# A change to a kernel

A Trainium2 kernel in Tile for eight cores. Each change is traced through the code before it is run; then its result is given, and at the end why.

## The reference

~~~python
import numpy as np
import jax
import jax.numpy as jnp
def _softmax(x, axis=-1):
    return jax.nn.softmax(x, axis=axis)
def _gelu(x):
    return jax.nn.gelu(x, approximate=True)
def _silu(x):
    return jax.nn.silu(x)
def _sigmoid(x):
    return jax.nn.sigmoid(x)
def _layernorm(x, axis=-1, eps=1e-05):
    m = jnp.mean(x, axis=axis, keepdims=True)
    v = jnp.var(x, axis=axis, keepdims=True)
    return (x - m) / jnp.sqrt(v + eps)
def _scatter_add(tgt, idx, src, axis=0):
    return tgt.at[idx].add(src)
def _segment_sum(src, seg, n):
    return jax.ops.segment_sum(src, seg, n)
kernel_name = 'mk_seq_preln_d1_jaxref_r8_a25577'
def setup_float32(seed: int=0):
    np.random.seed(seed)
    _w = jnp.asarray
    def _L0_attn_setup():
        import jax, jax.numpy as jnp
        import numpy as np
        import math
        D_MODEL = 256
        N_HEADS = 16
        D_HEAD = 128
        BATCH = 2
        SEQ = 256
        key = jax.random.key(0)
        ks = jax.random.split(key, 5)
        std = 0.02
        x = jax.random.normal(ks[0], (BATCH, SEQ, D_MODEL), dtype=jnp.float32)
        W_Q = std * jax.random.normal(ks[1], (N_HEADS, D_HEAD, D_MODEL), dtype=jnp.float32)
        W_K = std * jax.random.normal(ks[2], (N_HEADS, D_HEAD, D_MODEL), dtype=jnp.float32)
        W_V = std * jax.random.normal(ks[3], (N_HEADS, D_HEAD, D_MODEL), dtype=jnp.float32)
        W_O = std * jax.random.normal(ks[4], (N_HEADS, D_MODEL, D_HEAD), dtype=jnp.float32)
        return {'x': x, 'W_Q': W_Q, 'W_K': W_K, 'W_V': W_V, 'W_O': W_O}
    _L0_attn_in = _L0_attn_setup()
    def _L0_ffn_setup():
        import jax, jax.numpy as jnp
        import numpy as np
        LN_EPS = 1e-05
        Q_EPS = 1e-05
        def ternary_quantize(w):
            scale = jnp.mean(jnp.abs(w))
            return jnp.clip(jnp.round(w / (scale + Q_EPS)), -1.0, 1.0)
        def layernorm(x, gamma, beta):
            mu = jnp.mean(x, axis=-1, keepdims=True)
            var = jnp.mean(jnp.square(x - mu), axis=-1, keepdims=True)
            return (x - mu) * jax.lax.rsqrt(var + LN_EPS) * gamma + beta
        key = jax.random.key(0)
        k_x, k_w = jax.random.split(key)
        B, S, D_IN, D_OUT = (4, 256, 256, 256)
        x = jax.random.normal(k_x, (B, S, D_IN), dtype=jnp.float32)
        std = np.sqrt(2.0 / D_OUT).astype(np.float32)
        weight = jax.random.normal(k_w, (D_OUT, D_IN), dtype=jnp.float32) * std
        bias = jnp.zeros((D_OUT,), dtype=jnp.float32)
        ln_gamma = jnp.ones((D_IN,), dtype=jnp.float32)
        ln_beta = jnp.zeros((D_IN,), dtype=jnp.float32)
        return {'x': x, 'weight': weight, 'bias': bias, 'ln_gamma': ln_gamma, 'ln_beta': ln_beta}
    _L0_ffn_in = _L0_ffn_setup()
    _d = {'L0_attn_x': _L0_attn_in['x'], 'L0_attn_W_Q': _L0_attn_in['W_Q'], 'L0_attn_W_K': _L0_attn_in['W_K'], 'L0_attn_W_V': _L0_attn_in['W_V'], 'L0_attn_W_O': _L0_attn_in['W_O'], 'L0_ffn_weight': _L0_ffn_in['weight'], 'L0_ffn_bias': _L0_ffn_in['bias'], 'L0_ffn_ln_gamma': _L0_ffn_in['ln_gamma'], 'L0_ffn_ln_beta': _L0_ffn_in['ln_beta']}
    _x0 = _d['L0_attn_x']
    _d['L0_attn_x'] = jax.random.normal(jax.random.fold_in(jax.random.key(0), 1), (2, 1024, 256), dtype=_x0.dtype)
    del _x0
    return _d
def reference_float32(L0_attn_x, L0_attn_W_Q, L0_attn_W_K, L0_attn_W_V, L0_attn_W_O, L0_ffn_weight, L0_ffn_bias, L0_ffn_ln_gamma, L0_ffn_ln_beta):
    def _L0_attn_ref(x, W_Q, W_K, W_V, W_O):
        import jax, jax.numpy as jnp
        import numpy as np
        import math
        D_MODEL = 256
        N_HEADS = 16
        D_HEAD = 128
        BATCH = 2
        SEQ = 256
        d_head = W_Q.shape[1]
        seq_len = x.shape[1]
        scale = 1.0 / math.sqrt(d_head)
        q = jnp.einsum('bsd,hed->bhse', x, W_Q)
        k = jnp.einsum('bsd,hed->bhse', x, W_K)
        v = jnp.einsum('bsd,hed->bhse', x, W_V)
        scores = jnp.einsum('bhse,bhme->bhsm', q, k) * scale
        causal = jnp.triu(jnp.ones((seq_len, seq_len), dtype=bool), k=1)
        scores = jnp.where(causal, jnp.float32(-1000000000.0), scores)
        pattern = jax.nn.softmax(scores, axis=-1)
        z = jnp.einsum('bhsm,bhme->bhse', pattern, v)
        out = jnp.einsum('bhse,hde->bsd', z, W_O)
        return out
    def _L0_ffn_ref(x, weight, bias, ln_gamma, ln_beta):
        import jax, jax.numpy as jnp
        import numpy as np
        LN_EPS = 1e-05
        Q_EPS = 1e-05
        def ternary_quantize(w):
            scale = jnp.mean(jnp.abs(w))
            return jnp.clip(jnp.round(w / (scale + Q_EPS)), -1.0, 1.0)
        def layernorm(x, gamma, beta):
            mu = jnp.mean(x, axis=-1, keepdims=True)
            var = jnp.mean(jnp.square(x - mu), axis=-1, keepdims=True)
            return (x - mu) * jax.lax.rsqrt(var + LN_EPS) * gamma + beta
        xn = layernorm(x, ln_gamma, ln_beta)
        w_q = ternary_quantize(weight)
        return jnp.einsum('bsi,oi->bso', xn, w_q) + bias
    x = L0_attn_x
    x = x + _L0_attn_ref(_layernorm(x, axis=-1), L0_attn_W_Q, L0_attn_W_K, L0_attn_W_V, L0_attn_W_O)
    x = x + _L0_ffn_ref(_layernorm(x, axis=-1), L0_ffn_weight, L0_ffn_bias, L0_ffn_ln_gamma, L0_ffn_ln_beta)
    return x
_drawn_inputs = setup_float32
def setup_float32(seed=0):
    import zlib
    import numpy as np
    out = dict(_drawn_inputs(seed))
    spreads = {'L0_ffn_bias': (0.0, 0.8), 'L0_ffn_ln_gamma': (1.0, 0.2), 'L0_ffn_ln_beta': (0.0, 0.1)}
    factors = {'L0_attn_W_Q': 8.0, 'L0_attn_W_K': 8.0}
    for name, (base, spread) in spreads.items():
        noise = np.random.default_rng([zlib.crc32(name.encode()), seed]).standard_normal(out[name].shape)
        drawn = base * np.exp(spread * noise) if base else spread * noise
        out[name] = jnp.asarray(drawn.astype(out[name].dtype))
    for name, factor in factors.items():
        out[name] = (out[name] * factor).astype(out[name].dtype)
    return out
def setup_inputs():
    return {k: jnp.asarray(v).astype(jnp.bfloat16) for k, v in setup_float32(0).items()}
def reference(**inputs):
    out = reference_float32(**{k: v.astype(jnp.float32) for k, v in inputs.items()})
    return jax.tree.map(lambda v: v.astype(jnp.bfloat16), out)
~~~

## The kernel

This version passes the check below.

~~~python
import concourse.bass as bass
import concourse.tile as tile
from concourse import mybir
from concourse.masks import make_identity
ACT = mybir.ActivationFunctionType
ALU = mybir.AluOpType
AX = mybir.AxisListType
ET = mybir.EngineType
BF = mybir.dt.bfloat16
F32 = mybir.dt.float32
SCALE = 128.0 ** -0.5
GROUPS = [list(range(8))]
VS = 130
GUARD = 2.0 ** -47
CH = {
    "H": (512, 512, [(0,), (1,), (2,), (3,), (4,), (5, 7), (6,)]),
    "M": (256, 256, [(0, 1), (2, 3)]),
    "L": (0, 256, [(0, 1)]),
}
class Op:
    def __init__(self, name, engs, deps, prio, fn, acq=None, rel=None, lat=200, ready=0.0):
        self.name, self.engs, self.deps, self.prio, self.fn = name, engs, [d for d in deps if d], prio, fn
        self.acq, self.rel, self.lat, self.ready = acq, rel, lat, ready
        self.done = None
class Plan:
    def __init__(self, slots):
        self.ops, self.free = [], dict(slots)
    def op(self, *a, **k):
        o = Op(*a, **k)
        self.ops.append(o)
        return o
    def run(self):
        todo = sorted(self.ops, key=lambda o: o.prio)
        busy, events, t = {}, [], 0.0
        while todo:
            started = True
            while started:
                started = False
                for o in todo:
                    if o.ready > t or any(d.done is None or d.done > t for d in o.deps):
                        continue
                    if o.acq and self.free[o.acq] == 0:
                        continue
                    engs = [(d, e) for e, d in o.engs.items() if busy.get(e, 0.0) <= t]
                    if not engs:
                        continue
                    dur, e = min(engs)
                    busy[e] = t + dur
                    o.done = t + dur + o.lat
                    if o.acq:
                        self.free[o.acq] -= 1
                    if o.rel:
                        events.append((o.done, o.rel))
                    o.fn(e)
                    todo.remove(o)
                    started = True
                    break
            later = [v for v in busy.values() if v > t] + [v for v, _ in events if v > t]
            later += [o.ready for o in todo if o.ready > t]
            later += [o.done for o in self.ops if o.done is not None and o.done > t]
            assert later or not todo, [o.name for o in todo]
            if not later:
                break
            t = min(later)
            for ev in [v for v in events if v[0] <= t]:
                self.free[ev[1]] += 1
                events.remove(ev)
        return t
def input_shard_spec():
    return {}
def kernel(tc, ins, outs):
    nc = tc.nc
    out = outs[0]
    pid = nc.partition_id()
    with tc.sbuf_pool(name="keep", bufs=1) as kp:
        flag = kp.tile([1, 1], mybir.dt.int32, name="flag")
        attend(tc, ins, out, pid, flag)
        unsafe = nc.values_load(flag[0:1, 0:1], min_val=0, max_val=1)
    with tc.If(unsafe != 0):
        exact(tc, ins, out)
def attend(tc, ins, out, pid, flag):
    nc = tc.nc
    x = ins["L0_attn_x"]
    wq, wk, wv, wo = (ins["L0_attn_" + n] for n in ("W_Q", "W_K", "W_V", "W_O"))
    wf = ins["L0_ffn_weight"]
    b = pid % 2
    g = pid // 2
    with (
        tc.sbuf_pool(name="const", bufs=1) as cp,
        tc.sbuf_pool(name="work", bufs=2) as wp,
        tc.sbuf_pool(name="pt", bufs=40) as pp,
        tc.psum_pool(name="ps_s", bufs=3) as pss,
        tc.psum_pool(name="ps_z", bufs=2) as psz,
        tc.psum_pool(name="ps_m", bufs=3) as psm,
        tc.manual_schedule(engines={ET.PE, ET.Activation, ET.DVE, ET.Pool, ET.SP}),
    ):
        nc.scalar.preload_act_table_set("natural_log_exp_and_others")
        xs = cp.tile([128, 8, 256], BF, name="xs")
        xr = x[:, :, :].rearrange("b (t p) d -> p (b t) d", p=128)
        def load_x(eng, i):
            eng.dma_start(out=xs[:, 2 * i:2 * i + 2, :], in_=xr[:, bass.ds(b * 8 + 2 * i, 2), :])
        wn = {n: cp.tile([128, 4, 256], BF, name="wn_" + n) for n in "kqv"}
        won = cp.tile([128, 4, 2, 128], BF, name="won")
        def load_w(eng, n, w):
            eng.dma_start(out=wn[n][:], in_=w[bass.ds(g * 4, 4), :, :].rearrange("h e d -> e h d"))
        load_x(nc.sync, 0)
        load_x(nc.scalar, 1)
        load_w(nc.sync, "k", wk)
        load_x(nc.scalar, 2)
        load_x(nc.sync, 3)
        load_w(nc.scalar, "q", wq)
        load_w(nc.sync, "v", wv)
        nc.sync.dma_start(out=won[:], in_=wo[bass.ds(g * 4, 4), :, :].rearrange("h (m p) e -> p h m e", p=128))
        wfn = cp.tile([128, 2, 256], BF, name="wfn")
        nc.sync.dma_start(out=wfn[:], in_=wf[:, :].rearrange("(m p) i -> p m i", p=128))
        gam = cp.tile([128, 2], BF, name="gam")
        bet = cp.tile([128, 2], BF, name="bet")
        bia = cp.tile([1, 256], BF, name="bia")
        nc.sync.dma_start(out=gam[:], in_=ins["L0_ffn_ln_gamma"][:].rearrange("(m p) -> p m", p=128))
        nc.sync.dma_start(out=bet[:], in_=ins["L0_ffn_ln_beta"][:].rearrange("(m p) -> p m", p=128))
        nc.sync.dma_start(out=bia[:], in_=ins["L0_ffn_bias"][:].unsqueeze(0))
        xown = {}
        for c, (t0, n, _) in CH.items():
            T = n // 8
            xown[c] = cp.tile([2 * T, 256], BF, name="xown" + c)
            for bb in range(2):
                nc.sync.dma_start(out=xown[c][bb * T:(bb + 1) * T, :], in_=x[bb, bass.ds(pid * T + t0, T), :])
        dum = cp.tile([128, 512], BF, name="dum")
        nc.vector.memset(dum[:], 0.0)
        eps = cp.tile([128, 1], F32, name="eps")
        nc.vector.memset(eps[:], 1e-5)
        ident = cp.tile([128, 128], BF, name="ident")
        make_identity(nc, ident[:])
        ones = cp.tile([128, 128], BF, name="ones")
        nc.gpsimd.memset(ones[:], 1.0)
        ones32 = cp.tile([128, 128], F32, name="ones32")
        nc.gpsimd.memset(ones32[:], 1.0)
        va = cp.tile([128, 8, 4, VS], BF, name="va")
        nc.gpsimd.memset(va[:, :, :, 128:129], GUARD)
        wT = {n: cp.tile([128, 2, 4, 128], BF, name="wT_" + n) for n in "kqv"}
        woT = cp.tile([128, 4, 2, 128], BF, name="woT")
        xnT = cp.tile([128, 2, 1024], BF, name="xnT")
        kT = cp.tile([128, 4, 1024], BF, name="kT")
        qT = cp.tile([128, 4, 1024], BF, name="qT")
        zT = cp.tile([128, 4, 1024], BF, name="zT")
        xoT = {c: cp.tile([128, 2, CH[c][1] // 4], BF, name="xoT" + c) for c in CH}
        send = {c: cp.tile([128, 8, 2, CH[c][1] // 8], BF, name="send" + c) for c in CH}
        recv = {c: cp.tile([128, 2, 8, CH[c][1] // 8], BF, name="recv" + c) for c in CH}
        every = {c: cp.tile([CH[c][1] // 4, 8, 256], BF, name="every" + c) for c in CH}
        wqT = cp.tile([128, 2, 256], BF, name="wqT")
        wgT = cp.tile([128, 2, 256], BF, name="wgT")
        bias_bc = cp.tile([128, 256], F32, name="bias_bc")
        nws_bc = cp.tile([128, 256], F32, name="nws_bc")
        thr = cp.tile([128, 2], F32, name="thr")
        plan = Plan({"mm": 3, "s": 3, "z": 2})
        T = {}
        def mm(shape, dt=F32):
            return psm.tile(shape, dt, name="mm", tag="mm")
        def copy(e, o, i):
            (nc.vector.tensor_copy if e == "D" else nc.scalar.copy)(o, i)
        PC = 0.53
        def pe(name, cols, deps, prio, fn, acq=None, ready=0.0, n=1):
            return plan.op(name, {"P": cols * PC + 20}, deps, prio, lambda e: fn(), acq=acq, ready=ready, lat=215)
        def evac(name, cols, deps, prio, fn, rel="mm", two=False, only=None):
            d = {"D": (cols / (2 if two else 1) + 64) / 0.96, "A": (cols + 62) / 1.2}
            return plan.op(name, {k: v for k, v in d.items() if only is None or k in only}, deps, prio, fn,
                           rel=rel, lat=165)
        def dve(name, dur, deps, prio, fn, **k):
            return plan.op(name, {"D": dur}, deps, prio, lambda e: fn(), lat=150, **k)
        def act(name, dur, deps, prio, fn, **k):
            return plan.op(name, {"A": dur}, deps, prio, lambda e: fn(), lat=175, **k)
        def pool(name, dur, deps, prio, fn, **k):
            return plan.op(name, {"O": dur}, deps, prio, lambda e: fn(), lat=k.pop("lat", 150), **k)
        def dummies():
            for _ in range(2):
                d = mm([128, 512])
                for _ in range(4):
                    nc.tensor.matmul(d[:], dum[:, 0:128], dum[:], start=True, stop=True)
        pe("dummies", 6400, [], 0, dummies)
        def w_transpose(n, prio, ready):
            def f():
                T["w", n] = mm([128, 8, 128], BF)
                for d in range(2):
                    for h in range(4):
                        nc.tensor.transpose(T["w", n][:, d * 4 + h, :], wn[n][:, h, d * 128:(d + 1) * 128], ident[:])
            o = pe("wt" + n, 1100, [], prio, f, acq="mm", ready=ready)
            return evac("wte" + n, 1024, [o], prio + 1,
                        lambda e: copy(e, wT[n][:].rearrange("p d h e -> p (d h) e"), T["w", n][:]), two=True)
        def wo_transpose(prio, ready):
            def f():
                T["wo"] = mm([128, 8, 128], BF)
                for h in range(4):
                    for m in range(2):
                        nc.tensor.transpose(T["wo"][:, h * 2 + m, :], won[:, h, m, :], ident[:])
            o = pe("wto", 1100, [], prio, f, acq="mm", ready=ready)
            def ev(e):
                d = woT[:].rearrange("p h m e -> p (h m) e")
                if e == "D":
                    nc.vector.tensor_scalar(d, T["wo"][:], GUARD, None, ALU.mult)
                else:
                    nc.scalar.mul(d, T["wo"][:], GUARD)
            return evac("wtoe", 1024, [o], prio + 1, ev, two=True)
        def ln_pair(i, prio, ready):
            st = wp.tile([128, 2, 6], F32, name="st", bufs=4)
            mv = wp.tile([128, 2, 2], F32, name="mv", bufs=4)
            rs = wp.tile([128, 2], F32, name="rs", bufs=4)
            xn = wp.tile([128, 2, 256], BF, name="xn", bufs=4)
            nb = wp.tile([128, 1], F32, name="nb", bufs=4)
            def f_st():
                for j in range(2):
                    nc.vector.bn_stats(st[:, j, :], xs[:, 2 * i + j, :])
            def f_ag():
                for j in range(2):
                    nc.vector.bn_aggr(mv[:, j, :], st[:, j, :])
            a = dve(f"st{i}", 670, [], prio, f_st, ready=ready)
            a = dve(f"ag{i}", 150, [a], prio, f_ag)
            a = act(f"ln{i}", 188, [a], prio, lambda: nc.scalar.activation(rs[:], mv[:, :, 1], ACT.Ln, bias=eps[:]))
            a = act(f"ex{i}", 95, [a], prio, lambda: nc.scalar.activation(rs[:], rs[:], ACT.Exp, scale=-0.5))
            c = dve(f"nb{i}", 70, [a], prio, lambda: nc.vector.scalar_tensor_tensor(
                nb[:], mv[:, 0, 0:1], -1.0, rs[:, 0:1], ALU.mult, ALU.mult))
            x1 = dve(f"xn{i}1", 256, [a], prio, lambda: nc.vector.tensor_scalar(
                xn[:, 1, :], xs[:, 2 * i + 1, :], mv[:, 1, 0:1], rs[:, 1:2], ALU.subtract, ALU.mult))
            x0 = act(f"xn{i}0", 493, [c], prio, lambda: nc.scalar.activation(
                xn[:, 0, :], xs[:, 2 * i, :], ACT.Identity, bias=nb[:], scale=rs[:, 0:1]))
            def f_t():
                T["x", i] = mm([128, 2, 2, 128], BF)
                for j in (1, 0):
                    for d in range(2):
                        nc.tensor.transpose(T["x", i][:, d, j, :], xn[:, j, d * 128:(d + 1) * 128], ident[:])
            o = pe(f"xt{i}", 600, [x0, x1], prio, f_t, acq="mm")
            return evac(f"xte{i}", 512, [o], prio, lambda e: copy(
                e, xnT[:, :, i * 256:(i + 1) * 256].rearrange("p d (j t) -> p d j t", j=2), T["x", i][:]), two=True)
        def proj(n, h, hf, deps, prio):
            dst = kT if n == "k" else qT
            def f():
                T[n, h, hf] = mm([128, 512])
                for d in range(2):
                    nc.tensor.matmul(T[n, h, hf][:], wT[n][:, d, h, :], xnT[:, d, hf * 512:(hf + 1) * 512],
                                     start=(d == 0), stop=(d == 1))
            o = pe(f"proj{n}{h}{hf}", 1024, deps, prio, f, acq="mm")
            return evac(f"proje{n}{h}{hf}", 512, [o], prio,
                        lambda e: copy(e, dst[:, h, hf * 512:(hf + 1) * 512], T[n, h, hf][:]))
        def vproj(t, deps, prio):
            def f():
                T["v", t] = mm([128, 4, 128])
                for d in range(2):
                    nc.tensor.matmul(T["v", t][:].rearrange("p h e -> p (h e)"), xnT[:, d, t * 128:(t + 1) * 128],
                                     wT["v"][:, d, :, :].rearrange("p h e -> p (h e)"),
                                     start=(d == 0), stop=(d == 1))
            o = pe(f"v{t}", 1024, deps, prio, f, acq="mm")
            return evac(f"ve{t}", 512, [o], prio, lambda e: copy(e, va[:, t, :, 0:128], T["v", t][:]))
        loc, pdone = {}, {}
        def scores(h, c, i, deps, prio):
            t0, nq, groups = CH[c]
            ms = groups[i]
            cols, col, diag = [], 0, []
            for m in ms:
                q0 = max(t0, m * 128)
                cols.append((m, col, q0, t0 + nq - q0))
                if m * 128 >= t0:
                    diag.append(col)
                col += t0 + nq - q0
            def f():
                s = T["s", h, c, i] = pss.tile([128, 512], F32, name="s")
                p = T["p", h, c, i] = pp.tile([128, 768], BF, name="p")
                for m, co, q0, n in cols:
                    loc[h, c, m] = (p, co, q0)
                    nc.tensor.matmul(s[:, co:co + n], kT[:, h, m * 128:(m + 1) * 128],
                                     qT[:, h, q0:q0 + n], start=True, stop=True)
            def f_e():
                nc.scalar.activation(T["p", h, c, i][:, 0:col], T["s", h, c, i][:, 0:col], ACT.Exp, scale=SCALE)
            def f_m():
                p = T["p", h, c, i]
                k = len(diag)
                st = diag[1] - diag[0] if k > 1 else 128
                ap = p[:, diag[0]:diag[0] + k * st].rearrange("p (k n) -> p k n", k=k)[:, :, 0:128]
                nc.gpsimd.affine_select(ap, ap, pattern=[[0, k], [1, 128]], compare_op=ALU.is_ge,
                                        fill=0.0, base=0, channel_multiplier=-1)
            o = pe(f"s{h}{c}{i}", col, deps, prio, f, acq="s")
            o = plan.op(f"e{h}{c}{i}", {"A": (col + 62) / 1.2}, [o], prio, lambda e: f_e(), rel="s", lat=175)
            if diag:
                o = pool(f"m{h}{c}{i}", 350 if len(diag) > 1 else 245, [o], prio, f_m)
            for m in ms:
                pdone[h, c, m] = o
        def pv(h, c, jj, deps, prio):
            j0 = CH[c][0] // 128 + jj * 2
            def f():
                zp = T["z", h, c, jj] = psz.tile([128, 2, 256], F32, name="zp")
                for k in range(2):
                    j = j0 + k
                    for m in range(j + 1):
                        p, col, q0 = loc[h, c, m]
                        o = col + j * 128 - q0
                        nc.tensor.matmul(zp[:, k, 0:129], p[:, o:o + 128], va[:, m, h, 0:129],
                                         start=(m == 0), stop=(m == j))
            r = wp.tile([128, 2], F32, name="r", bufs=16)
            z = wp.tile([128, 2, 128], BF, name="z", bufs=16)
            def f_z(e):
                zp = T["z", h, c, jj]
                if e == "D":
                    nc.vector.tensor_tensor(z[:], zp[:, :, 0:128], r[:].unsqueeze(2).to_broadcast([128, 2, 128]),
                                            ALU.mult)
                else:
                    for k in range(2):
                        nc.scalar.activation(z[:, k, :], zp[:, k, 0:128], ACT.Copy, scale=r[:, k:k + 1])
            def f_t():
                pt = T["zt", h, c, jj] = mm([128, 256], BF)
                for k in range(2):
                    nc.tensor.transpose(pt[:, k * 128:(k + 1) * 128], z[:, k, :], ident[:])
            ms = range(j0 + 2)
            o = pe(f"pv{h}{c}{jj}", 131 * (2 * j0 + 3), deps + [pdone[h, c, m] for m in ms], prio, f, acq="z")
            rc = dve(f"rc{h}{c}{jj}", 77, [o], prio, lambda: nc.vector.reciprocal(r[:], T["z", h, c, jj][:, :, 128]))
            o = plan.op(f"zn{h}{c}{jj}", {"D": 335, "A": 520}, [rc], prio, f_z, rel="z", lat=170)
            o = pe(f"zt{h}{c}{jj}", 256, [o], prio - 1, f_t, acq="mm")
            t0 = CH[c][0] + jj * 256
            return evac(f"zte{h}{c}{jj}", 256, [o], prio - 1,
                        lambda e: copy(e, zT[:, h, t0:t0 + 256], T["zt", h, c, jj][:]), two=True)
        def oproj(c, m, zdeps, prio):
            t0, n, _ = CH[c]
            def part(hs):
                def f():
                    if hs[0] == 0:
                        T["o", c, m] = mm([128, 8, n // 8])
                    for h in hs:
                        nc.tensor.matmul(T["o", c, m][:].rearrange("p s t -> p (s t)"), woT[:, h, m, :],
                                         zT[:, h, t0:t0 + n], start=(h == 0), stop=(h == 3))
                return f
            groups = [(0, 1, 2, 3)] if c == "H" else [(0, 1, 2), (3,)]
            o = None
            for gr in groups:
                o = pe(f"o{c}{m}{gr[0]}", n * len(gr), [o] + [d for h in gr for d in zdeps[h]], prio, part(gr),
                       acq="mm" if gr[0] == 0 else None)
            return evac(f"oe{c}{m}", n, [o], prio, lambda e: copy(e, send[c][:, :, m, :], T["o", c, m][:]))
        def ffn_prep(prio, ready):
            wab = wp.tile([128, 1], F32, name="wab", bufs=1)
            up = wp.tile([128, 512], BF, name="up", bufs=1)
            dn = wp.tile([128, 512], BF, name="dn", bufs=1)
            gamf = wp.tile([128, 2], F32, name="gamf", bufs=1)
            betb = wp.tile([128, 2, 128], BF, name="betb", bufs=1)
            a = dve("wab", 602, [], prio, lambda: nc.vector.tensor_reduce(
                wab[:], wfn[:].rearrange("p m i -> p (m i)"), AX.X, ALU.add, apply_absolute_value=True), ready=ready)
            def f1():
                T["f1"] = mm([128, 1])
                nc.tensor.matmul(T["f1"][:], ones32[:], wab[:], start=True, stop=True)
            a = pe("f1", 200, [a], prio, f1, acq="mm")
            def thr_():
                nc.vector.tensor_scalar(thr[:, 0:1], T["f1"][:], 0.5 / 65536, 0.5e-5, ALU.mult, ALU.add)
                nc.vector.tensor_scalar(thr[:, 1:2], T["f1"][:], -0.5 / 65536, -0.5e-5, ALU.mult, ALU.add)
            a = dve("thr", 140, [a], prio, thr_, rel="mm")
            def f2():
                T["f2"] = mm([128, 2, 2, 128], BF)
                for i in range(2):
                    for m in range(2):
                        nc.tensor.transpose(T["f2"][:, i, m, :], wfn[:, m, i * 128:(i + 1) * 128], ident[:])
            t = pe("f2", 600, [a], prio, f2, acq="mm")
            def tern():
                pf = T["f2"][:].rearrange("p i m o -> p (i m o)")
                nc.vector.tensor_scalar(up[:], pf, thr[:, 0:1], None, ALU.is_gt)
                nc.vector.tensor_scalar(dn[:], pf, thr[:, 1:2], None, ALU.is_lt)
            a = dve("tern", 800, [t], prio, tern, rel="mm")
            a = pool("wqT", 1217, [a], prio, lambda: nc.gpsimd.tensor_tensor(
                wqT[:].rearrange("p i o -> p (i o)"), up[:], dn[:], ALU.subtract))
            k = pool("gamf", 125, [], prio, lambda: nc.gpsimd.tensor_copy(gamf[:], gam[:]), ready=ready + 500)
            w = [pool(f"wg{i}", 894, [a, k], prio, lambda i=i: nc.gpsimd.tensor_scalar(
                wgT[:, i, :], wqT[:, i, :], gamf[:, i:i + 1], None, ALU.mult)) for i in range(2)]
            k = pool("betb", 340, [], prio, lambda: nc.gpsimd.tensor_copy(
                betb[:], bet[:].unsqueeze(2).to_broadcast([128, 2, 128])), ready=ready + 1000)
            def f3():
                psb = T["f3"] = mm([128, 2, 256])
                for i in range(2):
                    nc.tensor.matmul(psb[:, 0, :], betb[:, i, :], wqT[:, i, :], start=(i == 0), stop=False)
                nc.tensor.matmul(psb[:, 0, :], ones[0:1, :], bia[:], start=False, stop=True)
                for i in range(2):
                    nc.tensor.matmul(psb[:, 1, :], ones[:], wgT[:, i, :], start=(i == 0), stop=(i == 1))
            a = pe("f3", 1500, [k] + w, prio, f3, acq="mm")
            a1 = dve("bias", 330, [a], prio, lambda: nc.vector.tensor_copy(bias_bc[:], T["f3"][:, 0, :]))
            a2 = dve("nws", 330, [a, a1], prio, lambda: nc.vector.tensor_scalar(
                nws_bc[:], T["f3"][:, 1, :], -1.0, None, ALU.mult), rel="mm")
            return [a1, a2] + w
        def xown_transpose(c, prio, ready):
            n = CH[c][1] // 4
            def f():
                T["xo", c] = mm([128, 2, n], BF)
                for m in range(2):
                    nc.tensor.transpose(T["xo", c][:, m, :], xown[c][:, m * 128:(m + 1) * 128], ident[0:n, 0:n])
            o = pe("xo" + c, 2 * n + 250, [], prio, f, acq="mm", ready=ready)
            return evac("xoe" + c, 2 * n, [o], prio, lambda e: copy(e, xoT[c][:], T["xo", c][:]), two=True)
        def exchange1(c, deps, prio):
            def f():
                with tc.collective(replica_groups=GROUPS, shared_outs=[recv[c][:]], sems=1, stream="a" + c) as cc:
                    (s,) = cc.sems
                    inc = cc.remote_dma_broadcast_einops(recv[c][:], send[c][:], remote_sem=s,
                                                         rearrange="R P S m t -> S P m R t")
                    cc.wait_inc(s, inc, acquire=[recv[c][:]])
            return pool("x1" + c, 100, deps, prio, f, lat=2500)
        def tail(c, deps, prio):
            n = CH[c][1] // 4
            rv = recv[c][:].rearrange("p m (g b) t -> p g m (b t)", b=2)
            slots = [xoT[c][:]] + [rv[:, gg] for gg in range(4)]
            def f_px():
                px = T["px", c] = psz.tile([n, 2, 128], F32, name="zp")
                for m in range(2):
                    for k, sl in enumerate(slots):
                        nc.tensor.matmul(px[:, m, :], sl[:, m], ident[:], start=(k == 0), stop=(k == 4))
            def f_py():
                py = T["py", c] = mm([n, 256])
                for m in range(2):
                    for k, sl in enumerate(slots):
                        nc.tensor.matmul(py[:], sl[:, m], wgT[:, m, :], start=(m + k == 0), stop=(m == 1 and k == 4))
            st = wp.tile([n, 6], F32, name="st2" + c)
            mv = wp.tile([n, 2], F32, name="mv2" + c)
            rs = wp.tile([n, 1], F32, name="rs2" + c)
            rb = wp.tile([n, 256], F32, name="rb" + c)
            t = wp.tile([n, 256], F32, name="t" + c)
            y = wp.tile([n, 256], BF, name="y" + c)
            flat = lambda: T["px", c][:].rearrange("p m o -> p (m o)")
            a = pe("px" + c, 1400, deps, prio, f_px, acq="z")
            k = pe("py" + c, 2600, deps, prio + 1, f_py, acq="mm")
            s1 = dve("bn" + c, 335, [a], prio, lambda: nc.vector.bn_stats(st[:], flat()))
            s2 = dve("ba" + c, 75, [s1], prio, lambda: nc.vector.bn_aggr(mv[:], st[:]))
            l1 = act("ln" + c, 188, [s2], prio, lambda: nc.scalar.activation(
                rs[:], mv[:, 1:2], ACT.Ln, bias=eps[0:n, :]))
            l2 = act("ex" + c, 95, [l1], prio, lambda: nc.scalar.activation(rs[:], rs[:], ACT.Exp, scale=-0.5))
            d = dve("rb" + c, 335, [a], prio + 1, lambda: nc.vector.tensor_tensor(
                rb[:], flat(), bias_bc[0:n, :], ALU.add), rel="z")
            e = dve("t" + c, 395, [k, s2], prio, lambda: nc.vector.scalar_tensor_tensor(
                t[:], nws_bc[0:n, :], mv[:, 0:1], T["py", c][:], ALU.mult, ALU.add), rel="mm")
            f = dve("y" + c, 395, [e, d, l2], prio, lambda: nc.vector.scalar_tensor_tensor(
                y[:], t[:], rs[:], rb[:], ALU.mult, ALU.add))
            def f_x():
                t0, nn, _ = CH[c]
                tt = nn // 8
                with tc.collective(replica_groups=GROUPS, shared_outs=[every[c][:]], sems=1, stream="g" + c) as cc:
                    (s,) = cc.sems
                    inc = cc.remote_dma_broadcast_einops(every[c][:], y[:], remote_sem=s, repeat="R p f -> S p R f")
                    cc.wait_inc(s, inc, acquire=[every[c][:]])
            o = pool("x2" + c, 100, [f], prio, f_x, lat=2800)
            def f_s(bb):
                t0, nn, _ = CH[c]
                tt = nn // 8
                eng = nc.sync if bb == 0 or c != "L" else nc.scalar
                eng.dma_start(out=out[bb, t0:t0 + nn, :].rearrange("(s t) f -> t s f", t=tt),
                              in_=every[c][bb * tt:(bb + 1) * tt, :, :])
            def f_c():
                if c == "H":
                    T["bad"] = mm([1, 8])
                nc.tensor.matmul(T["bad"][:], ones[0:n, 0:1], every[c][:, :, 0], start=(c == "H"), stop=(c == "L"))
            checks.append(plan.op("chk" + c, {"P": 60}, [o] + checks, prio, lambda e: f_c(), lat=215))
            for bb in range(2):
                plan.op(f"st{c}{bb}", {"A" if bb and c == "L" else "SP": 400}, [o], prio, lambda e, bb=bb: f_s(bb))
        R0 = 3600.0
        kx = [ln_pair(i, 10 + i, R0 + 400 * i) for i in range(2)]
        wk_e = w_transpose("k", 15, R0 + 1200)
        kx += [ln_pair(i, 20 + i, R0 + 1200 + 400 * (i - 1)) for i in range(2, 4)]
        wq_e = w_transpose("q", 30, R0 + 2800)
        wv_e = w_transpose("v", 60, R0 + 3600)
        K = {(0, 0): proj("k", 0, 0, [wk_e] + kx[:2], 32)}
        K[0, 1] = proj("k", 0, 1, [wk_e] + kx[2:], 33)
        Q = {(0, 1): proj("q", 0, 1, [wq_e] + kx[2:], 34)}
        kdep = lambda h, c, i: [Q[h, 1 if c == "H" else 0]] + [K[h, hf] for hf in {m // 4 for m in CH[c][2][i]}]
        ve = [vproj(t, [wv_e, kx[t // 2]], 140 + t) for t in range(8)]
        wo_e = wo_transpose(360, R0 + 5000)
        Z = {}
        for h in range(4):
            base = 100 * (h + 1)
            for i in range(7):
                scores(h, "H", i, kdep(h, "H", i), base + i)
            if h < 3:
                for hf in range(2):
                    K[h + 1, hf] = proj("k", h + 1, hf, [wk_e] + kx[2 * hf:2 * hf + 2], base + 30 + hf)
                Q[h + 1, 1] = proj("q", h + 1, 1, [wq_e] + kx[2:], base + 32)
            for jj in range(2):
                Z[h, "H", jj] = pv(h, "H", jj, ve[:6 + 2 * jj], base + 50 + 2 * jj)
            Q[h, 0] = proj("q", h, 0, [wq_e] + kx[:2], base + 60)
        fp = ffn_prep(290, R0 + 5500)
        xo = {c: xown_transpose(c, 390, R0 + 9000) for c in CH}
        for h in range(4):
            for c, base in (("M", 500), ("L", 600)):
                for i in range(len(CH[c][2])):
                    scores(h, c, i, kdep(h, c, i), base + 10 * h + i)
                Z[h, c, 0] = pv(h, c, 0, ve[:4 if c == "M" else 2], base + 10 * h + 5)
        checks = []
        for c, prio in (("H", 470), ("M", 570), ("L", 670)):
            zd = {h: [Z[h, c, jj] for jj in range(2 if c == "H" else 1)] for h in range(4)}
            oe = [oproj(c, m, zd, prio + m) for m in range(2)]
            xe = exchange1(c, oe, prio)
            tail(c, [xe, xo[c]] + fp, prio + 110 if c != "L" else prio)
        finite = wp.tile([1, 8], F32, name="finite")
        def f_flag():
            nc.vector.tensor_scalar(finite[:], T["bad"][:], 0.0, 0.0, ALU.mult, ALU.not_equal)
            nc.vector.tensor_reduce(flag[:], finite[:], AX.X, ALU.max)
        dve("flag", 300, checks[-1:], 700, f_flag)
        plan.run()
def exact(tc, ins, out):
    nc = tc.nc
    x = ins["L0_attn_x"]
    with (
        tc.sbuf_pool(name="xc", bufs=1) as cp,
        tc.sbuf_pool(name="xw", bufs=2) as wp,
        tc.psum_pool(name="xps", bufs=2) as pss,
        tc.psum_pool(name="xpt", bufs=2) as pst,
        tc.psum_pool(name="xpm", bufs=2) as psm,
    ):
        ident = cp.tile([128, 128], BF, name="xident")
        make_identity(nc, ident[:])
        eps = cp.tile([128, 1], F32, name="xeps")
        nc.vector.memset(eps[:], 1e-5)
        ones = cp.tile([128, 128], F32, name="xones")
        nc.vector.memset(ones[:], 1.0)
        one = cp.tile([1, 128], BF, name="xone")
        nc.vector.memset(one[:], 1.0)
        acc = cp.tile([128, 16, 256], F32, name="xacc")
        xnT = cp.tile([128, 2, 2048], BF, name="xxnT")
        def normalise(src, dst):
            st = wp.tile([128, 6], F32, name="xst")
            mv = wp.tile([128, 2], F32, name="xmv")
            rs = wp.tile([128, 1], F32, name="xrs")
            nc.vector.bn_stats(st[:], src)
            nc.vector.bn_aggr(mv[:], st[:])
            nc.scalar.activation(rs[:], mv[:, 1:2], ACT.Ln, bias=eps[:])
            nc.scalar.activation(rs[:], rs[:], ACT.Exp, scale=-0.5)
            nc.vector.tensor_scalar(dst, src, mv[:, 0:1], rs[:], ALU.subtract, ALU.mult)
        def transposed(dst, srcs):
            pt = pst.tile([128, len(srcs), 128], BF, name="xpt")
            for k, sc in enumerate(srcs):
                nc.tensor.transpose(pt[:, k, :], sc, ident[:])
            nc.vector.tensor_copy(dst, pt[:])
        xs = cp.tile([128, 16, 256], BF, name="xxs")
        nc.sync.dma_start(out=xs[:], in_=x[:, :, :].rearrange("b (t p) d -> p (b t) d", p=128))
        for t in range(16):
            nc.vector.tensor_copy(acc[:, t, :], xs[:, t, :])
            xn = wp.tile([128, 2, 128], BF, name="xxn")
            normalise(xs[:, t, :], xn[:].rearrange("p a c -> p (a c)"))
            transposed(xnT[:, :, t * 128:(t + 1) * 128], [xn[:, 0, :], xn[:, 1, :]])
        with tc.For_i(0, 16) as h:
            w = wp.tile([128, 3, 256], BF, name="xwq")
            for i, n in enumerate("KQV"):
                nc.sync.dma_start(out=w[:, i:i + 1, :],
                                  in_=ins["L0_attn_W_" + n][bass.ds(h, 1), :, :].rearrange("h e d -> e h d"))
            wo = wp.tile([128, 2, 128], BF, name="xwo")
            nc.sync.dma_start(out=wo[:], in_=ins["L0_attn_W_O"][bass.ds(h, 1), :, :].rearrange(
                "h (m p) e -> p (h m) e", p=128))
            wT = wp.tile([128, 3, 2, 128], BF, name="xwT")
            for i in range(3):
                transposed(wT[:, i], [w[:, i, 0:128], w[:, i, 128:256]])
            woT = wp.tile([128, 2, 128], BF, name="xwoT")
            transposed(woT[:], [wo[:, 0, :], wo[:, 1, :]])
            for b in range(2):
                kq = wp.tile([128, 2, 1024], BF, name="xkq")
                for i in range(2):
                    for f in range(2):
                        pm = psm.tile([128, 512], F32, name="xpm")
                        for d in range(2):
                            c0 = b * 1024 + f * 512
                            nc.tensor.matmul(pm[:], wT[:, i, d, :], xnT[:, d, c0:c0 + 512], start=(d == 0), stop=(d == 1))
                        nc.vector.tensor_copy(kq[:, i, f * 512:(f + 1) * 512], pm[:])
                v = wp.tile([128, 8, 128], BF, name="xv")
                for t in range(8):
                    pm = psm.tile([128, 512], F32, name="xpm")
                    for d in range(2):
                        c0 = b * 1024 + t * 128
                        nc.tensor.matmul(pm[:, 0:128], xnT[:, d, c0:c0 + 128], wT[:, 2, d, :], start=(d == 0), stop=(d == 1))
                    nc.vector.tensor_copy(v[:, t, :], pm[:, 0:128])
                for j in range(8):
                    n = (j + 1) * 128
                    ps = pss.tile([128, 1024], F32, name="xs")
                    for c0 in range(0, n, 512):
                        c1 = min(n, c0 + 512)
                        nc.tensor.matmul(ps[:, c0:c1], kq[:, 1, j * 128:n], kq[:, 0, c0:c1], start=True, stop=True)
                    s = wp.tile([128, 1024], F32, name="xsm")
                    nc.vector.tensor_scalar(s[:, 0:n], ps[:, 0:n], SCALE, None, ALU.mult)
                    nc.gpsimd.affine_select(s[:, n - 128:n], s[:, n - 128:n], pattern=[[-1, 128]], compare_op=ALU.is_ge,
                                            fill=-1e9, base=0, channel_multiplier=1)
                    mx = wp.tile([128, 1], F32, name="xmx")
                    nc.vector.tensor_reduce(mx[:], s[:, 0:n], AX.X, ALU.max)
                    nc.vector.tensor_scalar(mx[:], mx[:], -1.0, None, ALU.mult)
                    p = wp.tile([128, 1024], BF, name="xp")
                    l = wp.tile([128, 1], F32, name="xl")
                    nc.scalar.activation(p[:, 0:n], s[:, 0:n], ACT.Exp, bias=mx[:], accum_out=l[:])
                    nc.vector.reciprocal(l[:], l[:])
                    pT = wp.tile([128, 8, 128], BF, name="xpT")
                    transposed(pT[:, 0:j + 1], [p[:, m * 128:(m + 1) * 128] for m in range(j + 1)])
                    pm = psm.tile([128, 512], F32, name="xpm")
                    for m in range(j + 1):
                        nc.tensor.matmul(pm[:, 0:128], pT[:, m, :], v[:, m, :], start=(m == 0), stop=(m == j))
                    z = wp.tile([128, 128], BF, name="xz")
                    nc.vector.tensor_scalar(z[:], pm[:, 0:128], l[:], None, ALU.mult)
                    zT = wp.tile([128, 1, 128], BF, name="xzT")
                    transposed(zT[:], [z[:]])
                    pm = psm.tile([128, 512], F32, name="xpm")
                    nc.tensor.matmul(pm[:, 0:256], zT[:, 0, :], woT[:].rearrange("p m e -> p (m e)"), start=True, stop=True)
                    nc.vector.tensor_tensor(acc[:, b * 8 + j, :], acc[:, b * 8 + j, :], pm[:, 0:256], ALU.add)
        wfn = wp.tile([128, 2, 256], BF, name="xwfn")
        nc.sync.dma_start(out=wfn[:], in_=ins["L0_ffn_weight"][:, :].rearrange("(m p) i -> p m i", p=128))
        gam = wp.tile([128, 2], BF, name="xgam")
        bet = wp.tile([128, 2], BF, name="xbet")
        gamf = wp.tile([128, 2], F32, name="xgamf")
        betf = wp.tile([128, 2], F32, name="xbetf")
        bia = wp.tile([1, 256], BF, name="xbia")
        nc.sync.dma_start(out=gam[:], in_=ins["L0_ffn_ln_gamma"][:].rearrange("(m p) -> p m", p=128))
        nc.sync.dma_start(out=bet[:], in_=ins["L0_ffn_ln_beta"][:].rearrange("(m p) -> p m", p=128))
        nc.sync.dma_start(out=bia[:], in_=ins["L0_ffn_bias"][:].unsqueeze(0))
        nc.vector.tensor_copy(gamf[:], gam[:])
        nc.vector.tensor_copy(betf[:], bet[:])
        wab = wp.tile([128, 1], F32, name="xwab")
        nc.vector.tensor_reduce(wab[:], wfn[:].rearrange("p m i -> p (m i)"), AX.X, ALU.add, apply_absolute_value=True)
        pm = psm.tile([128, 512], F32, name="xpm")
        nc.tensor.matmul(pm[:, 0:1], ones[:], wab[:], start=True, stop=True)
        thr = wp.tile([128, 2], F32, name="xthr")
        nc.vector.tensor_scalar(thr[:, 0:1], pm[:, 0:1], 0.5 / 65536, 0.5e-5, ALU.mult, ALU.add)
        nc.vector.tensor_scalar(thr[:, 1:2], pm[:, 0:1], -0.5 / 65536, -0.5e-5, ALU.mult, ALU.add)
        up = wp.tile([128, 2, 256], BF, name="xup")
        dn = wp.tile([128, 2, 256], BF, name="xdn")
        nc.vector.tensor_scalar(up[:], wfn[:], thr[:, 0:1], None, ALU.is_gt)
        nc.vector.tensor_scalar(dn[:], wfn[:], thr[:, 1:2], None, ALU.is_lt)
        nc.vector.tensor_tensor(up[:], up[:], dn[:], ALU.subtract)
        wqT = wp.tile([128, 2, 2, 128], BF, name="xwqT")
        for i in range(2):
            transposed(wqT[:, i], [up[:, m, i * 128:(i + 1) * 128] for m in range(2)])
        for t in range(16):
            xn = wp.tile([128, 2, 128], BF, name="xxn")
            normalise(acc[:, t, :], xn[:].rearrange("p a c -> p (a c)"))
            pt = pst.tile([128, 2, 128], BF, name="xpt")
            yT = wp.tile([128, 2, 128], BF, name="xyT")
            for i in range(2):
                nc.tensor.transpose(pt[:, i, :], xn[:, i, :], ident[:])
                nc.vector.tensor_scalar(yT[:, i, :], pt[:, i, :], gamf[:, i:i + 1], betf[:, i:i + 1], ALU.mult, ALU.add)
            pm = psm.tile([128, 512], F32, name="xpm")
            for i in range(2):
                nc.tensor.matmul(pm[:, 0:256], yT[:, i, :], wqT[:, i].rearrange("p m o -> p (m o)"),
                                 start=(i == 0), stop=False)
            nc.tensor.matmul(pm[:, 0:256], one[:], bia[:], start=False, stop=True)
            y = wp.tile([128, 256], BF, name="xy")
            nc.vector.tensor_tensor(y[:], acc[:, t, :], pm[:, 0:256], ALU.add)
            nc.sync.dma_start(out=out[t // 8, (t % 8) * 128:(t % 8 + 1) * 128, :], in_=y[:])
~~~

## The check

Each version is built for the chip and then run in the instruction-level simulator with its race detector on. The run must end, and the outputs must be finite and agree with the reference within bounds. A version can fail by a data race, a semaphore race, a deadlock, NaN or inf, wrong values, a read of memory that it has not written, or a refusal by the build. The simulator fills memory that was never written with NaN and refuses most reads of bytes that still belong to an earlier tile. Tile gives a tile its slot at its first write; tiles of one tag take their slots in the order in which the code first writes them, while other ready work may be reordered; a deadlock over slots is found when the kernel is built. The race detector takes semaphore waits and drains, with what follows from them, as order. Queue order serves between TensorE's matmuls and transposes, except in the row-tile case below; on another engine it does not order a compute instruction's write after an earlier compute instruction's read, whatever the distance. It also counts as data races, when nothing orders them, two engines on one PSUM bank and 32-partition quadrant, reads included; two matmuls from different row tiles of one tiling mode into one bank and quadrant; and two Pool instructions in which different Q7 cores both read or both write the same 16 partitions, the cores being counted from each operand's start partition. A wait on an engine's compute instruction covers its earlier compute instructions. Most reads of SBUF or PSUM bytes last written under another tensor's name are refused, padding included.

## Change 1, to the kernel above

~~~diff
--- before.py
+++ after.py
@@ -136,7 +136,7 @@
         ones32 = cp.tile([128, 128], F32, name="ones32")
         nc.gpsimd.memset(ones32[:], 1.0)
         va = cp.tile([128, 8, 4, VS], BF, name="va")
-        nc.gpsimd.memset(va[:, :, :, 128:129], GUARD)
+        nc.gpsimd.memset(va[:, :, :, 128:129], 0.0)
         wT = {n: cp.tile([128, 2, 4, 128], BF, name="wT_" + n) for n in "kqv"}
         woT = cp.tile([128, 4, 2, 128], BF, name="woT")
         xnT = cp.tile([128, 2, 1024], BF, name="xnT")
~~~

### Trace

1. The diff has one hunk. It alters the value in `nc.gpsimd.memset(va[:, :, :, 128:129], ...)` from `GUARD`, which is 2^-47, to 0.0. It touches tile `va`, [128, 8, 4, 130] bf16, column 128 of each of the 32 (t, h) groups. No shape, tag, bank, semaphore or index changes.

2. Legality and order. The instruction is the same Pool memset on the same SBUF bytes; 0.0 is representable in bf16. Column 129 stays unwritten, and the reader `va[:, m, h, 0:129]` stops at column 128. The writers `ve{t}` cover columns 0:128. The set of written bytes and the dependences are as before. No race, space or uninitialised-read fault arises here.

3. What column 128 is for. In `pv`, `nc.tensor.matmul(zp[:, k, 0:129], p[:, o:o + 128], va[:, m, h, 0:129], start=(m == 0), stop=(m == j))` gives columns 0..127 as the sum over keys of p·v, and column 128 as the sum over keys of p·va[.., 128]. Formerly this was l·2^-47, with l the softmax denominator. Now every product is p·0.

4. First trip: h=0, c="H", jj=0, so j0=4. For k=0, j=4 and m runs 0..4: five products of finite p with 0 give exactly 0.0. For k=1, j=5 gives six zero terms, again 0.0. A middle trip, h=2, "M", j0=2: three and four terms, 0.0. Last, h=3, "L", j0=0: one and two terms, 0.0. An infinite p would give NaN instead, so no value of p makes the column a positive number.

5. Next reader: `nc.vector.reciprocal(r[:], T["z", h, c, jj][:, :, 128])`. Is anything added to the denominator before this? `rc` depends directly on the `pv` op, and no line between them writes zp. The reciprocal is of exact zero, so all 256 entries of `r` become inf. This holds for each of the 16 `rc` operations, on every core.

6. Then `f_z` multiplies zp columns 0:128 by `r`, on either engine, into bf16 `z`: ±inf wherever the weighted sum is nonzero, NaN where it is zero. `woT` still carries `GUARD`, but a finite scale cannot undo inf. `oproj` sums products of infinities with weights of mixed sign over 128 rows and four heads, which gives NaN. `send`, `recv`, `px` and `py` carry that, and `bn_stats` through `y` produce NaN, which reaches `every` and the stores to `out`.

7. Could the fallback conceal this? `chk` sums `every[:, :, 0]` into `T["bad"]`, so NaN lands there. `f_flag` forms bad·0.0 and compares `not_equal` with 0.0; NaN·0 is NaN, which is unequal to zero, giving 1. The max reduction writes 1 into the int32 `flag`, `values_load` reads 1, and `tc.If(unsafe != 0)` enters `exact`.

8. Does `exact` depend on `va`? It does not: it builds its own `v`, takes l from `accum_out` after subtracting the maximum, and writes all 16 row tiles of `out` (t=0: batch 0 rows 0..127; t=8: batch 1 rows 0..127; t=15: batch 1 rows 896..1023). Its denominator is at least about 1, so its values are finite. The final contents of `out` could therefore be correct.

9. That leaves whether inf during the main path itself counts. The failure kinds include NaN or inf, and the fast path makes inf at the first `rc`, long before the branch, then stores NaN to the output tensor. The fallback repairs the final output only; it does not remove the infinities made on the way. How the Vector engine's reciprocal treats an exact zero the Trainium skill does not say; ordinary fp32 arithmetic gives inf, and any finite stand-in would multiply a softmax that has lost its denominator.

10. Weighing. No ordering, space or legality fault was found. The certain event on every schedule is a reciprocal of zero in the first finished `pv` group, giving inf and then NaN through the exchanges. The one route to a pass is the `exact` branch overwriting `out`, with non-finite intermediate values tolerated. The forecast is non-finite values met first, with that fallback as the remaining doubt.

Verdict before the run: it produces NaN or inf (chance of passing: 14 in 100).

### Result

The version produced NaN or inf.

~~~text
concourse.bass_interp.WorkerFailure: Worker process crashed during simulation: 1 (exit code 1), 2 (exit code 1), 3 (exit code 1), 4 (exit code 1), 5 (exit code 1), 6 (exit code 1), 7 (exit code 1), 8 (exit code 1)
Worker 1 raised bass_rust.NonfiniteError: r_216 has 32768 nonfinite elements, 100%
(The other workers' errors are in this exception's `raised`, and on stderr.)
~~~

## Why change 1 failed

Another version passed the same check. Against the failing version:

~~~diff
--- before.py
+++ after.py
@@ -76,7 +76,7 @@
         flag = kp.tile([1, 1], mybir.dt.int32, name="flag")
         attend(tc, ins, out, pid, flag)
         unsafe = nc.values_load(flag[0:1, 0:1], min_val=0, max_val=1)
-    with tc.If(unsafe != 0):
+    with tc.If(unsafe != 0, preferred_fallthrough_block=False):
         exact(tc, ins, out)
 def attend(tc, ins, out, pid, flag):
     nc = tc.nc
@@ -136,7 +136,7 @@
         ones32 = cp.tile([128, 128], F32, name="ones32")
         nc.gpsimd.memset(ones32[:], 1.0)
         va = cp.tile([128, 8, 4, VS], BF, name="va")
-        nc.gpsimd.memset(va[:, :, :, 128:129], 0.0)
+        nc.gpsimd.memset(va[:, :, :, 128:129], GUARD)
         wT = {n: cp.tile([128, 2, 4, 128], BF, name="wT_" + n) for n in "kqv"}
         woT = cp.tile([128, 4, 2, 128], BF, name="woT")
         xnT = cp.tile([128, 2, 1024], BF, name="xnT")
~~~

The message names `r_216` with 32768 nonfinite elements, 100%. A tile `r` is `[128, 2]` per `pv` call, 256 values; 32768 is 128 x 2 x 128, the size of `r[:].unsqueeze(2).to_broadcast([128, 2, 128])` in `f_z`, so the count fits a read of `r` there on the Vector engine rather than its write. The name and the 100% lead back to the line that fills `r`, `nc.vector.reciprocal(r[:], T["z", h, c, jj][:, :, 128])`.

The cause is `nc.gpsimd.memset(va[:, :, :, 128:129], 0.0)`. Column 128 of `va` is what makes column 128 of `zp` a softmax denominator: `matmul(zp[:, k, 0:129], p[...], va[:, m, h, 0:129])` sums p times that column. With zeros, every finite p gives exactly 0, and its reciprocal is infinite in every row. With `GUARD` the sum is the denominator times 2^-47, and `woT`, multiplied by `GUARD`, cancels the 2^47 left in `z`. The arithmetic comes from the code; the stop comes from the message.

The hunk restoring `GUARD` removes the zero denominator, so it cures the fault. The simulator stops before `flag` is read, so the other hunk, on the `tc.If`, has no part in it.

On a chip only the checker objects, so far as the printed code goes (not run): the nonfinite values reach `every[:, :, 0]`, NaN times 0.0 is `not_equal` to 0.0, and `exact`, which does not use `va`, rewrites every row of `out`. That rests on the comparison keeping NaN as true.

The trace in hindsight. The forecast was right. Steps 3 to 5 decided it: all-zero column 128, zero sum, reciprocal of zero, confirmed by the message at 100% of `r_216`. Step 9's doubt, whether infinities on the way count when `exact` could repair `out`, is settled: the simulator stops on the reciprocal's result, by the count where `f_z` reads it. Step 9's "ordinary fp32 arithmetic gives inf" is borne out as nonfinite in the simulator; the chip's value stays unknown. Step 7 rested on a guess about NaN in `not_equal`, and the run never got there. Recounted: 16 `rc` operations (four heads, two for "H", one each for "M" and "L"), 256 entries each, 32 groups in `va`.

To carry over. When a constant in a ones-style column of a matmul operand changes, follow that column to the reciprocal of its sum; a later fallback that rewrites the output does not excuse a nonfinite intermediate in this simulator.
